# A change to a kernel

A Trainium2 kernel in raw Bass for eight cores. Each change is traced through the code before it is run; then its result is given, and at the end why.

## The inputs

From the reference program:

~~~python
kernel_name = 'mk_seq_preln_d1_jaxref_1024_773b11'
def setup_inputs(seed: int = 0):
    np.random.seed(seed)
    _w = jnp.asarray
    def _L0_attn_setup():
        import jax, jax.numpy as jnp
        import numpy as np
        key = jax.random.key(seed)
        ks = jax.random.split(key, 5)
        B, T, D = (4, 4096, 1024)
        x = jax.random.normal(ks[0], (B, T, D), dtype=jnp.float32)
        Wqkv = jax.random.normal(ks[1], (D, 3 * D), dtype=jnp.float32) * D ** (-0.5)
        bqkv = jax.random.normal(ks[2], (3 * D,), dtype=jnp.float32) * 0.02
        Wout = jax.random.normal(ks[3], (D, D), dtype=jnp.float32) * D ** (-0.5)
        bout = jax.random.normal(ks[4], (D,), dtype=jnp.float32) * 0.02
        return {'x': x, 'Wqkv': Wqkv, 'bqkv': bqkv, 'Wout': Wout, 'bout': bout}
    _L0_attn_in = _L0_attn_setup()
    def _L0_ffn_setup():
        import jax, jax.numpy as jnp
        import numpy as np
        LN_EPS = 1e-05
        def layer_norm(x, g, b):
            mu = jnp.mean(x, axis=-1, keepdims=True)
            var = jnp.mean(jnp.square(x - mu), axis=-1, keepdims=True)
            return (x - mu) * jax.lax.rsqrt(var + LN_EPS) * g + b
        def ternary_quant(w):
            scale = 1.0 / jnp.clip(jnp.mean(jnp.abs(w)), 1e-05)
            wq = jnp.clip(jnp.round(w * scale), -1.0, 1.0) / scale
            return w + jax.lax.stop_gradient(wq - w)
        key = jax.random.key(seed)
        ks = jax.random.split(key, 3)
        dim, hidden = (1024, 4096)
        B, S = (8, 1024)
        x = jax.random.normal(ks[0], (B, S, dim), dtype=jnp.float32)
        w1 = jax.random.normal(ks[1], (hidden, dim), dtype=jnp.float32) * 0.02
        w2 = jax.random.normal(ks[2], (dim, hidden), dtype=jnp.float32) * 0.02
        return {'x': x, 'ln1_g': jnp.ones((dim,), jnp.float32), 'ln1_b': jnp.zeros((dim,), jnp.float32), 'w1': w1, 'b1': jnp.zeros((hidden,), jnp.float32), 'ln2_g': jnp.ones((hidden,), jnp.float32), 'ln2_b': jnp.zeros((hidden,), jnp.float32), 'w2': w2, 'b2': jnp.zeros((dim,), jnp.float32)}
    _L0_ffn_in = _L0_ffn_setup()
    _d = {
        "L0_attn_x": _L0_attn_in["x"],
        "L0_attn_Wqkv": _L0_attn_in["Wqkv"],
        "L0_attn_bqkv": _L0_attn_in["bqkv"],
        "L0_attn_Wout": _L0_attn_in["Wout"],
        "L0_attn_bout": _L0_attn_in["bout"],
        "L0_ffn_ln1_g": _L0_ffn_in["ln1_g"],
        "L0_ffn_ln1_b": _L0_ffn_in["ln1_b"],
        "L0_ffn_w1": _L0_ffn_in["w1"],
        "L0_ffn_b1": _L0_ffn_in["b1"],
        "L0_ffn_ln2_g": _L0_ffn_in["ln2_g"],
        "L0_ffn_ln2_b": _L0_ffn_in["ln2_b"],
        "L0_ffn_w2": _L0_ffn_in["w2"],
        "L0_ffn_b2": _L0_ffn_in["b2"],
    }
    _x0 = _d["L0_attn_x"]
    _d["L0_attn_x"] = jax.random.normal(jax.random.fold_in(jax.random.key(seed), 1), (8, 4096, 1024), dtype=_x0.dtype)
    del _x0
    return _d
~~~

## The kernel

This version passes the check below. Parts that the changes do not touch are left out, as marked.

~~~python
# ... lines 1 to 6 stand in the diff
F32 = mybir.dt.float32
BF16 = mybir.dt.bfloat16
FP8 = mybir.dt.float8e4
I8 = mybir.dt.int8
AF = mybir.ActivationFunctionType
ALU = mybir.AluOpType
AX = mybir.AxisListType
D = 1024
# ... lines 15 to 17 left out
C_BQ = 0
C_G1 = 8
C_B1L = 16
C_B1F = 24
C_G2 = 56
# ... lines 23 to 29 stand in the diff
        self.name = name
        self.n = 0
    def inc(self, inst, k=1):
        inst.then_inc(self.h, k)
        self.n += k
        return inst
def build_program(T):
    NT = T // 128
    NG = NT // 4
    nc = bass.Bass("TRN2", target_bir_lowering=False)
    x_d = nc.dram_tensor("x", [T, D], F32, kind="ExternalInput").ap()
    wqkv_d = nc.dram_tensor("wqkv", [D, E3], F32, kind="ExternalInput").ap()
    wout_d = nc.dram_tensor("wout", [D, D], F32, kind="ExternalInput").ap()
    w1t_d = nc.dram_tensor("w1t", [D, H], F32, kind="ExternalInput").ap()
    w2t_d = nc.dram_tensor("w2t", [H, D], F32, kind="ExternalInput").ap()
    cols_d = nc.dram_tensor("cols", [128, N_COLS], F32, kind="ExternalInput").ap()
    bkv_d = nc.dram_tensor("bkv", [1, 2 * D], F32, kind="ExternalInput").ap()
    bout_d = nc.dram_tensor("bout", [1, D], F32, kind="ExternalInput").ap()
    b2_d = nc.dram_tensor("b2", [1, D], F32, kind="ExternalInput").ap()
    out_d = nc.dram_tensor("out", [T, D], F32, kind="ExternalOutput").ap()
    x2_d = nc.dram_tensor("x2scr", [T, D], F32, kind="Internal").ap()
    zs_d = nc.dram_tensor("zscr", [4 * 128, 8 * 512], BF16, kind="Internal").ap()
    ident_d = nc.inline_tensor(np.eye(128, dtype=np.float32).astype(ml_dtypes.bfloat16))
    sel_np = np.zeros((4, 256), np.float32)
    sel_np[0:2, 0:128] = 1.0
    sel_np[2:4, 128:256] = 1.0
    sel_d = nc.inline_tensor(sel_np)
    es = ExitStack()
    def sb(name, shape, dtype):
# ... lines 59 to 64 stand in the diff
    t1w = sb("t1w", [128, 16 * 512], FP8)
    t2w = sb("t2w", [128, 16 * 512], FP8)
    t3w = sb("t3w", [128, 16 * 512], FP8)
    t4w = sb("t4w", [128, 16 * 512], FP8)
    identb = sb("identb", [128, 128], BF16)
    onesf = sb("onesf", [128, 128], F32)
    cols = sb("cols_sb", [128, N_COLS], F32)
    gb4 = sb("gb4", [128, 128], BF16)
    cst = sb("cst", [128, 4], F32)
    wpart = sb("wpart", [128, 64], F32)
    mc = sb("mc", [128, 12], F32)
# ... lines 76 to 81 left out
    def sbA(name, shape, dtype):
        return esA.enter_context(nc.sbuf_tensor(name, shape, dtype))
    sbA("pad_w1q", [128, NQ1 * 1024], FP8)
    bkvb = sbA("bkvb", [128, 2 * D], F32)
    kb = sbA("kb", [128, D], F32)
    wkv = sbA("wkv", [128, 8 * 2 * D], BF16)
# ... lines 88 to 93 stand in the diff
    with nc.sbuf_tensor("brow", [1, 2 * D], F32) as brow:
        pass
    wst = sbA("wst", [128, 4 * 1024], F32)
    r8 = sbA("r8", [128, 2 * 1024], I8)
    h1 = sbA("h1", [128, 2 * D], BF16)
    acc = sbA("acc", [128, D], F32)
    jk = sbA("jk", [128, D], BF16)
    esA.close()
    esB = ExitStack()
    def sbB(name, shape, dtype):
        return esB.enter_context(nc.sbuf_tensor(name, shape, dtype))
# ... lines 105 to 118 left out
    def sbC(name, shape, dtype):
        return esC.enter_context(nc.sbuf_tensor(name, shape, dtype))
# ... lines 121 to 136 left out
    tps = p1.enter_context(nc.psum_tensor("tps", [128, D], BF16))
    mis = p1.enter_context(nc.psum_tensor("mis", [128, 512], F32))
    kvps = [p1.enter_context(nc.psum_tensor(f"kvps{i}", [128, D], F32)) for i in range(3)]
# ... lines 140 to 142 left out
    p2.enter_context(nc.psum_tensor("pad_mis2", [128, 512], F32))
    q1ps = p2.enter_context(nc.psum_tensor("q1ps", [128, 512], F32))
    zps = p2.enter_context(nc.psum_tensor("zps", [128, 1024], BF16))
    patt = [p2.enter_context(nc.psum_tensor(f"patt{i}", [128, D], F32)) for i in range(2)]
# ... lines 147 to 150 left out
    p3.enter_context(nc.psum_tensor("pad_mis3", [128, 512], F32))
    y1p1 = p3.enter_context(nc.psum_tensor("y1p1", [128, 512], F32))
    y2x = p3.enter_context(nc.psum_tensor("y2x", [128, 512], F32))
    y2p = [p3.enter_context(nc.psum_tensor(f"y2p{i}", [128, D], F32)) for i in range(2)]
# ... lines 155 to 159 left out
    wl = [S(f"wl{i}") for i in range(4)]
# ... lines 161 to 164 left out
    kwl = [S(f"kwl{i}") for i in range(8)]
    vwl = [S(f"vwl{i}") for i in range(8)]
    wql = S("wql"); wol = [S(f"wol{i}") for i in range(2)]
    idl = S("idl"); coll = S("coll"); bkl = S("bkl"); bkm = S("bkm"); bkd = S("bkd"); boutl = S("boutl")
    b2l = S("b2l"); sell = S("sell")
    cini = S("cini"); gbd = S("gbd")
    bnd = S("bnd"); lsd = S("lsd"); h1d = S("h1d"); tpd = S("tpd"); hev = S("hev")
    kvm = S("kvm"); kve = S("kve"); knd = S("knd"); pd = S("pd"); acd = S("acd")
    wca = S("wca"); mrd = S("mrd"); mmm = S("mmm"); msc = S("msc"); q1d = S("q1d")
    kvf = S("kvf"); kvr = S("kvr")
    qmm = S("qmm"); qrd = S("qrd"); nad = S("nad"); qnm = S("qnm"); qns = S("qns")
    atm = S("atm"); xbd = S("xbd"); x2d = S("x2d"); rsd = S("rsd"); r2d = S("r2d"); z1d = S("z1d"); zpm = S("zpm")
    zev = S("zev"); q2d = S("q2d")
    y1d = S("y1d"); gld = S("gld"); sqd = S("sqd"); aqd = S("aqd"); h4d = S("h4d"); asd = S("asd")
    smm = S("smm"); vr2 = S("vr2"); sd2 = S("sd2"); y2d = S("y2d"); od = S("od")
    zst = [S(f"zst{i}") for i in range(4)]
# ... lines 181 to 202 stand in the diff
    assert 3 * (NT - 2) >= NH
    def w1_src(i):
        c, qd = i // 4, i % 4
        return w1t_d[c * 128:(c + 1) * 128, qd * 1024:(qd + 1) * 1024]
    def w2_src(r):
# ... lines 208 to 211 left out
    def wslot(s):
        return wst[:, s * 1024:(s + 1) * 1024]
    def w2slot(h):
        return wst2[:, (h % 3) * 512:(h % 3 + 1) * 512]
    def half_src(h):
        if h < N1H:
            i, hh = NQ1 + h // 2, h % 2
            return w1_src(i)[:, hh * 512:(hh + 1) * 512]
        r, hh = (h - N1H) // 2, h % 2
        return w2_src(r)[:, hh * 512:(hh + 1) * 512]
    def half_dst(h):
        if h < N1H:
            i, hh = NQ1 + h // 2, h % 2
            return w1_dst(i)[:, hh * 512:(hh + 1) * 512]
# ... lines 226 to 244 left out
        if s == 0 and 2 <= e < 6:
            return patt[(e - 2) // 2][:, (e % 2) * 512:(e % 2 + 1) * 512]
        return qps[e % 2][:, :]
    kv_order = ([(j, 0) for j in range(NK)] + [(j, 1) for j in range(NK)]
                + [(j, v) for j in range(NK, NT) for v in range(2)])
# ... lines 250 to 255 stand in the diff
        return z1T[:, slot * 4096:(slot + 1) * 4096]
    def ztile(n):
        zg = zgroup(n // 4).rearrange("p (c t) -> p c t", c=8)
        return zg[:, :, (n % 4) * 128:(n % 4 + 1) * 128]
    def zblock(n, c):
        o = (n // 4) * 4096 + c * 512 + (n % 4) * 128
        return z1T[:, o:o + 128]
    def zmoving(slot, c):
        return z1T[:, slot * 4096 + c * 512:slot * 4096 + (c + 1) * 512]
    def w2blk(r, hh):
        o = hh * 16384 + r * 512
# ... lines 267 to 309 left out
    with es, nc.Block() as block:
        @block.sync
        def _(sy):
            def load_x(n):
                xl[n % 4].inc(sy.dma_start(out=xslot(n), in_=rows(x_d, n % NT)), 16)
            def store_z(g):
                sy.wait_ge(zev.h, 4 * g + 4)
                zst[g - 4].inc(sy.dma_start(out=zs_d[(g - 4) * 128:(g - 3) * 128, :],
# ... lines 318 to 331 stand in the diff
                sy.wait_ge(z1d.h, t + 1)
                load_x(NT + t + 4)
                if t % 4 == 1 and 4 <= t // 4 - 1 < 7:
                    store_z(t // 4 - 1)
            for k in range(4):
                sy.wait_ge(x2s[k].h, 16 * (NT // 4))
            sy.wait_ge(z1d.h, NT)
            for t in range(4):
                x2l[t].inc(sy.dma_start(out=x2slot(t), in_=rows(x2_d, t)), 16)
            sy.wait_ge(zpm.h, NT)
            sell.inc(sy.dma_start(out=selb[:, :], in_=sel_d.ap()), 16)
            b2l.inc(sy.dma_start(out=beta2b[:, :], in_=b2_d.broadcast_to([128, D])), 16)
            store_z(6)
            store_z(7)
            for k, t in enumerate(stores):
                sy.wait_ge(od.h, k + 1)
                ost[t % 4].inc(sy.dma_start(out=rows(out_d, t), in_=x2slot(t)), 16)
                if t + 4 < NT:
                    sy.wait_ge(ost[t % 4].h, 16 * (t // 4 + 1))
                    x2l[t % 4].inc(sy.dma_start(out=x2slot(t), in_=rows(x2_d, t + 4)), 16)
                g = k // 4
                if k % 4 == 3 and 1 <= g < 5:
                    sy.wait_ge(y1d.h, 32 * (g + 2))
                    sy.wait_ge(zst[g - 1].h, 16)
                    zld[g - 1].inc(sy.dma_start(out=zgroup(zslot(g + 3)),
                                                in_=zs_d[(g - 1) * 128:g * 128, :]), 16)
            for k in range(4):
                sy.wait_ge(ost[k].h, 16 * (NT // 4))
        @block.gpsimd
        def _(gp):
            for c in range(8):
                kwl[c].inc(gp.dma_start(out=wkv[:, c * 2 * D:c * 2 * D + D],
                                        in_=wqkv_d[c * 128:(c + 1) * 128, D:2 * D]), 16)
            for c in range(8):
                vwl[c].inc(gp.dma_start(out=wkv[:, c * 2 * D + D:(c + 1) * 2 * D],
                                        in_=wqkv_d[c * 128:(c + 1) * 128, 2 * D:3 * D]), 16)
            acd.inc(gp.memset(acc[:, :], 0.0))
# ... lines 369 to 384 stand in the diff
            accumulate(NT - 1)
            gp.wait_ge(acd.h, NT + 1)
            for c in range(6, 8):
                wol[1].inc(gp.dma_start(out=wout[:, c * D:(c + 1) * D],
                                        in_=wout_d[c * 128:(c + 1) * 128, :]), 16)
            def xb(t):
                n = NT + t
                if t == 0:
                    gp.wait_ge(boutl.h, 16)
                gp.wait_ge(xl[n % 4].h, 16 * (n // 4 + 1))
                xbd.inc(gp.tensor_tensor(out=xslot(n), in0=xslot(n), in1=boutb[:, :],
                                         op=ALU.add))
            def norm_add(s, e):
                gp.wait_ge(qrd.h, 8 * s + e + 1)
                b = sq[:, (e % 2) * 512:(e % 2 + 1) * 512]
                if e == 0:
                    if s >= 1:
                        gp.wait_ge(qnm.h, s)
                    nad.inc(gp.tensor_copy(out=nacc[:, :], in_=b))
                else:
                    gp.wait_ge(nad.h, 8 * s + e)
                    nad.inc(gp.tensor_tensor(out=nacc[:, :], in0=nacc[:, :], in1=b,
# ... lines 407 to 418 left out
            for g in range(NG):
                for m in range(32):
                    k = 32 * g + m
                    gp.wait_ge(sqd.h, k + 1)
                    a = accq[:, (g % 2) * 512:(g % 2 + 1) * 512]
                    b = sqb[:, (m % 2) * 512:(m % 2 + 1) * 512]
                    if m == 0:
                        if g >= 2:
                            gp.wait_ge(smm.h, g - 1)
                        aqd.inc(gp.tensor_copy(out=a, in_=b))
                    else:
                        gp.wait_ge(aqd.h, k)
                        aqd.inc(gp.tensor_tensor(out=a, in0=a, in1=b, op=ALU.add))
                if g == 0:
                    gp.wait_ge(cbd.h, 2)
                for t in range(4) if g == 0 else ():
                    gp.wait_ge(x2l[t % 4].h, 16 * (t // 4 + 1))
                    xb2.inc(gp.tensor_tensor(out=x2slot(t), in0=x2slot(t),
                                             in1=beta2b[:, :], op=ALU.add))
        @block.scalar
        def _(sc):
            idl.inc(sc.dma_start(out=identb[:, :], in_=ident_d.ap()), 16)
            bkl.inc(sc.dma_start(out=brow[:, :], in_=bkv_d), 16)
            coll.inc(sc.dma_start(out=cols[:, :], in_=cols_d), 16)
            def ln_std(n, tile_scale, tile_bias):
                st = stA[:, (n % 4) * 16:(n % 4 + 1) * 16]
# ... lines 445 to 472 stand in the diff
                if n >= 2:
                    sc.wait_ge(tpd.h, n - 1)
                h1d.inc(sc.activation(out=h1[:, (n % 2) * D:(n % 2 + 1) * D], in_=xslot(n),
                                      func=AF.Identity, scale=st[:, 15:16],
                                      bias=st[:, 13:14]))
            def k_norm(j):
                ks = kst[:, (j % 4) * 3:(j % 4 + 1) * 3]
                sc.wait_ge(kve.h, kv_pos[j, 0] + 1)
                sc.activation(out=jk[:, :], in_=kbuf(j), func=AF.Square,
# ... lines 482 to 511 stand in the diff
            def round2(h):
                sc.wait_ge(w2l[h % 3].h, 16 * (h // 3 + 1))
                if h == N1H:
                    sc.wait_ge(msc.h, 2)
                if h >= 2:
                    sc.wait_ge(q2d.h, h - 1)
                k = 1 if h < N1H else 3
                r2d.inc(sc.activation(out=r82[:, (h % 2) * 512:(h % 2 + 1) * 512],
                                      in_=w2slot(h), func=AF.Identity,
                                      scale=mc[:, k:k + 1], bias=cst[:, 2:3]))
# ... lines 522 to 524 left out
            def q_chunk(s, e):
                sc.wait_ge(qmm.h, 8 * s + e + 1)
                ps = qpsum(s, e)
                src = ps
# ... lines 529 to 533 left out
                if s % 2 == 1:
                    src = ps.rearrange("p (r k) -> p r k", r=4)
                sc.activation(out=qchunk(s, e), in_=src, func=AF.Identity,
                              scale=kvc[:, e:e + 1], bias=kvc[:, 8 + e:9 + e])
                if s >= 1 or e >= 2:
                    sc.wait_ge(nad.h, 8 * s + e - 1)
                qrd.inc(sc.activation(out=sq[:, (e % 2) * 512:(e % 2 + 1) * 512],
                                      in_=ps, func=AF.Square,
                                      bias=cols[:, C_BQ + e:C_BQ + e + 1]))
            def z1_norm(t):
# ... lines 544 to 549 left out
                z1d.inc(sc.activation(out=z1[:, (t % 2) * D:(t % 2 + 1) * D],
                                      in_=xslot(NT + t), func=AF.Identity,
                                      scale=st[:, 15:16], bias=st[:, 13:14]))
            def store_x2(t):
                x2s[t % 4].inc(sc.dma_start(out=rows(x2_d, t), in_=xslot(NT + t)), 16)
            sc.wait_ge(wca.h, NW)
            sc.wait_ge(q1d.h, NQ1)
# ... lines 557 to 561 left out
            for t in range(NT):
# ... lines 563 to 567 left out
                if t >= 1:
                    ln_std(NT + t - 1, 1.0 + EPS, cst[:, 1:2])
# ... lines 570 to 574 left out
                if i == 0:
                    sc.wait_ge(qnm.h, s + 1)
                    qns.inc(sc.activation(out=qst[:, (s % 2) * 8:(s % 2) * 8 + 4],
                                          in_=mis[:, 16:20], func=AF.Sqrt))
# ... lines 579 to 584 left out
            ln_std(2 * NT - 1, 1.0 + EPS, cst[:, 1:2])
# ... lines 586 to 597 left out
            for g in range(NG):
                for m in range(32):
# ... lines 600 to 603 left out
                    gld.inc(sc.activation(out=h4r[:, (m % 4) * 512:(m % 4 + 1) * 512],
                                          in_=y1p[m % 2][:, :], func=AF.Gelu,
                                          scale=mc[:, 0:1],
                                          bias=cols[:, C_B1F + m:C_B1F + m + 1]))
# ... lines 608 to 613 left out
                if g + 1 < NG:
                    sc.drain()
                    sc.activation(out=kst[:, 0:1], in_=cst[:, 2:3], func=AF.Gelu,
                                  bias=cst[:, 2:3])
        @block.tensor
        def _(te):
            def transposes(j):
                te.wait_ge(h1d.h, j + 1)
                if j >= 1:
                    te.wait_ge(hev.h, j)
                hs = h1[:, (j % 2) * D:(j % 2 + 1) * D]
                for c in range(8):
                    mm = te.transpose(out=tps[:, c * 128:(c + 1) * 128],
# ... lines 627 to 678 stand in the diff
                    te.wait_ge(wql.h, 16 * 8)
                if k == 1:
                    te.wait_ge(kve.h, 2 * NT)
                if k >= 8:
                    te.wait_ge(qrd.h, k - 1)
                elif k >= 6:
                    te.wait_ge(qrd.h, k - 5)
                for c in range(8):
                    mm = te.matmul(out=qpsum(s, e),
# ... lines 688 to 690 left out
                qmm.inc(mm)
            def column_sums(r0, r1):
                for r in range(r0, r1):
# ... lines 694 to 697 left out
                    for hh in range(2):
                        mm = te.matmul(out=qps[hh][0:4, :],
                                       lhsT=gb4[:, r * 4:(r + 1) * 4],
                                       rhs=w2blk(r, hh),
                                       start=(r == 0), stop=(r == 31))
                if r1 == 32:
                    csm.inc(mm)
            def z_transposes(t):
# ... lines 706 to 709 left out
                for c in range(8):
                    mm = te.transpose(out=zps[:, c * 128:(c + 1) * 128],
                                      in_=zs[:, c * 128:(c + 1) * 128],
                                      identity=identb[:, :])
                zpm.inc(mm)
            def query_norms(s):
                te.wait_ge(nad.h, 8 * s + 8)
                for k in range(4):
                    mm = te.matmul(out=mis[:, 16 + k:17 + k],
                                   lhsT=nacc[:, k * 128:(k + 1) * 128],
                                   rhs=onesf[:, 0:1], start=True, stop=True)
                qnm.inc(mm)
            def attn(s, i):
# ... lines 723 to 729 left out
                for c in range(8):
# ... lines 731 to 736 left out
                    for hh in range(2):
                        mm = te.matmul(out=patt[t % 2][:, hh * 512:(hh + 1) * 512],
                                       lhsT=qblock(s, c, i),
                                       rhs=wout[:, c * D + hh * 512:c * D + (hh + 1) * 512],
                                       start=(c == 0), stop=(c == 7))
                atm.inc(mm)
            for e in range(6):
                q_mm(0, e)
            te.wait_ge(acd.h, NT + 1)
            te.wait_ge(msc.h, 2)
            for e in range(8):
                mm = te.matmul(out=mis[:, 8 + e:9 + e], lhsT=acc[:, e * 128:(e + 1) * 128],
                               rhs=onesf[:, 0:1], start=True, stop=True)
            kvf.inc(mm)
# ... lines 751 to 764 left out
            def y1_mm(g, m):
# ... lines 766 to 770 left out
                if k == 0:
                    te.wait_ge(q1d.h, NQ1)
# ... lines 773 to 776 left out
                for c in range(8):
                    mm = te.matmul(out=y1p[m % 2][:, :],
# ... lines 779 to 781 left out
                y1d.inc(mm)
            def product(g, p, u):
                if p == 1:
                    if g == 1:
                        te.wait_ge(od.h, 4)
                    else:
                        te.wait_ge(y2r.h, rd_of(g - 1, 7, u))
                    te.wait_ge(h4d.h, 32 * g + 16)
                elif p == 2:
                    if g >= 2:
                        te.wait_ge(y2r.h, rd_of(g - 1, 3, u))
                    te.wait_ge(h4d.h, 32 * g + 32)
                elif p in (6, 7, 5, 3):
                    before = {6: 1, 7: 6, 5: 2, 3: 5}[p]
                    te.wait_ge(ssd.h, 4 * (g - 1) + {5: 1, 6: 2, 7: 3, 3: 4}[p])
                    te.wait_ge(y2r.h, rd_of(g, before, u))
                if g == 1 and p in (4, 6, 5, 7):
                    te.wait_ge(td.h, {5: 1, 7: 2, 6: 3, 4: 4}[p])
                for r in range(16):
                    mm = te.matmul(out=pbank(p, u), lhsT=left(p, r, u), rhs=right(p, r),
                                   start=(r == 0 and p in (1, 2, 4, 5)),
                                   stop=(r == 15), skip_group_check=True)
                y2d.inc(mm)
            def statistics(g):
                te.wait_ge(aqd.h, 32 * g + 32)
                te.wait_ge(asd.h, 32 * g + 32)
                for i in range(4):
                    te.matmul(out=mis[:, 24 + i:25 + i],
                              lhsT=accs[:, (g % 2) * 512 + i * 128:(g % 2) * 512 + (i + 1) * 128],
                              rhs=onesf[:, 0:1], start=True, stop=True)
                    mm = te.matmul(out=mis[:, 28 + i:29 + i],
                                   lhsT=accq[:, (g % 2) * 512 + i * 128:(g % 2) * 512 + (i + 1) * 128],
                                   rhs=onesf[:, 0:1], start=True, stop=True)
                smm.inc(mm)
            def y2_mm(g, i):
# ... lines 817 to 821 left out
                for m in range(32):
                    if i == 0:
                        te.wait_ge(h4d.h, 32 * g + m + 1)
                    for hh in range(2):
                        mm = te.matmul(out=y2p[t % 2][:, hh * 512:(hh + 1) * 512],
                                       lhsT=h4T[:, m * 512 + i * 128:m * 512 + (i + 1) * 128],
                                       rhs=w2blk(m, hh),
                                       start=(m == 0), stop=(m == 31))
                y2d.inc(mm)
            for g in range(NG):
                for m in range(32):
# ... lines 833 to 835 left out
                    if g == 0 and m == 8:
                        te.wait_ge(x2d.h, NT)
                        te.wait_ge(sell.h, 16)
                        for part in range(2):
                            for hh in range(2):
                                mm = te.matmul(out=y2p[1 - part][:, hh * 512:(hh + 1) * 512],
                                               lhsT=selb[0:4, part * 128:(part + 1) * 128],
                                               rhs=rowsb[0:4, hh * 512:(hh + 1) * 512],
                                               start=True, stop=True)
                            bcm.inc(mm)
# ... lines 846 to 851 left out
                for p, u in pseq:
                    product(g, p, u)
# ... lines 854 to 856 left out
        def _(dv):
            dv.memset(onesf[:, :], 1.0)
            dv.memset(cst[:, 0:1], EPS)
            dv.memset(cst[:, 1:2], EPS * EPS)
            dv.memset(cst[:, 2:3], 0.0)
            cini.inc(dv.drain())
            def stats(n):
# ... lines 864 to 867 left out
                dv.drain()
                bnd.inc(dv.bn_aggr(out=st[:, 12:14], in_=st[:, 0:12]))
            def rstd(n):
                st = stA[:, (n % 4) * 16:(n % 4 + 1) * 16]
                dv.wait_ge(lsd.h, n + 1)
                dv.reciprocal(out=st[:, 15:16], in_=st[:, 14:15])
                dv.drain()
                rsd.inc(dv.scalar_tensor_tensor(out=st[:, 13:14], in0=st[:, 12:13],
                                                scalar=-1.0, in1=st[:, 15:16],
                                                op0=ALU.mult, op1=ALU.mult))
            def stats_a1(n):
# ... lines 879 to 896 stand in the diff
                kve.inc(dv.tensor_tensor(out=kbuf(j), in0=kvps[idx % 3][:, :],
                                         in1=bkvb[:, 0:D], op=ALU.add))
# ... lines 899 to 915 stand in the diff
                    if j == at:
                        dv.wait_ge(wca.h, last + 1)
                        mrd.inc(dv.reduce_sum(out=mc[:, 8 + w:9 + w],
                                              in_=wpart[:, 32 * w:32 * w + 32], axis=AX.X))
                    if j == at + 2 or (j == NT and at + 2 == NT):
                        dv.wait_ge(mmm.h, w + 1)
                        dv.tensor_scalar(out=mc[:, 2 * w:2 * w + 1], in0=mis[:, w:w + 1],
                                         scalar1=1.0 / (H * D), scalar2=EPS,
                                         op0=ALU.mult, op1=ALU.max)
                        dv.drain()
                        msc.inc(dv.reciprocal(out=mc[:, 2 * w + 1:2 * w + 2],
                                              in_=mc[:, 2 * w:2 * w + 1]))
                        dv.drain()
# ... lines 929 to 941 stand in the diff
                if j + 3 < NT:
# ... lines 943 to 950 stand in the diff
                    dv.wait_ge(coll.h, 16)
                    g3 = gb4[:, :].rearrange("p (r k) -> p r k", k=4)
                    for k0, c0 in ((0, C_G2), (2, C_B2L)):
                        src = cols[:, c0:c0 + 32]
                        dv.tensor_copy(out=g3[:, :, k0], in_=src)
                        dv.drain()
                        last = dv.tensor_tensor(out=g3[:, :, k0 + 1], in0=src,
                                                in1=g3[:, :, k0], op=ALU.subtract)
                    gbd.inc(last)
# ... lines 960 to 966 stand in the diff
                dv.wait_ge(r2d.h, h + 1)
                if h == N1H:
                    dv.wait_ge(kvm.h, 2 * NT)
                q2d.inc(dv.tensor_scalar(out=half_dst(h),
# ... lines 971 to 973 left out
            def z_evac(t):
                dv.wait_ge(zpm.h, t + 1)
                for c in range(8):
                    last = dv.tensor_scalar(
                        out=zblock(t, c),
# ... lines 979 to 983 left out
            def residual(s, i):
# ... lines 985 to 991 left out
                dv.drain()
            dv.wait_ge(kvf.h, 1)
            dv.tensor_copy(out=kvc[:, 0:8], in_=mis[:, 8:16])
            dv.drain()
            kvr.inc(dv.tensor_tensor(out=kvc[:, 8:16], in0=kvc[:, 0:8],
                                     in1=cols[:, C_BQ:C_BQ + 8], op=ALU.mult))
            for t in range(NT):
                s, i = t // 4, t % 4
                if i == 0:
# ... lines 1001 to 1003 left out
                    dv.drain()
                if t == NT - 1:
                    dv.wait_ge(csm.h, 1)
                    for hh in range(2):
                        rwd.inc(dv.tensor_copy(out=rowsb[0:4, hh * 512:(hh + 1) * 512],
                                               in_=qps[hh][0:4, :]))
# ... lines 1010 to 1015 left out
                rstd(NT + t)
# ... lines 1017 to 1035 left out
            def tail(g, i):
# ... lines 1037 to 1043 left out
                dv.drain()
# ... lines 1045 to 1047 left out
            def weight_sum(out, in0, in1):
# ... lines 1049 to 1053 left out
                dv.drain()
            def moments(g):
                sv = sB[:, (g % 2) * 32:(g % 2 + 1) * 32]
                dv.wait_ge(smm.h, g + 1)
                dv.tensor_scalar(out=sv[:, 0:4], in0=mis[:, 24:28], scalar1=1.0 / H,
                                 scalar2=None, op0=ALU.mult)
                dv.tensor_scalar(out=sv[:, 4:8], in0=mis[:, 28:32], scalar1=1.0 / H,
                                 scalar2=EPS, op0=ALU.mult, op1=ALU.add)
                dv.drain()
                dv.tensor_tensor(out=sv[:, 8:12], in0=sv[:, 0:4], in1=sv[:, 0:4],
                                 op=ALU.mult)
                dv.drain()
                vr2.inc(dv.tensor_tensor(out=sv[:, 12:16], in0=sv[:, 4:8], in1=sv[:, 8:12],
                                         op=ALU.subtract))
            def factors(g):
# ... lines 1069 to 1071 left out
                dv.drain()
                dv.tensor_scalar(out=sv[:, 24:28], in0=sv[:, 20:24], scalar1=mc[:, 2:3],
# ... lines 1074 to 1076 left out
                dv.drain()
            def constants(g, i):
# ... lines 1079 to 1083 left out
                dv.drain()
                dv.tensor_tensor(out=xs, in0=xs, in1=beta2b[:, :], op=ALU.add)
                dv.drain()
            def add_product(g, p, u):
                dv.wait_ge(y2d.h, y2_done(g - 1) + pseq.index((p, u)) + 1)
                for i, hh in reads[p, u]:
# ... lines 1090 to 1092 left out
                    xs = x2slot(i)[:, hh * 512:(hh + 1) * 512]
# ... lines 1094 to 1098 left out
                if p in (7, 3):
                    od.inc(dv.drain())
                else:
                    dv.drain()
            for g in range(NG):
                for m in range(32):
# ... lines 1105 to 1107 left out
                    if g == 0 and m == 9:
                        dv.wait_ge(bcm.h, 1)
                        cbd.inc(dv.tensor_scalar(out=cs2b[:, :], in0=y2p[1][:, :],
                                                 scalar1=mc[:, 2:3], scalar2=None,
# ... lines 1112 to 1114 left out
                        cbd.inc(dv.scalar_tensor_tensor(out=beta2b[:, :], in0=y2p[0][:, :],
                                                        scalar=mc[:, 2:3], in1=beta2b[:, :],
# ... lines 1117 to 1131 left out
                dv.drain()
                ssd.inc(dv.tensor_tensor(out=s3d(s1t), in0=hq(0, 1), in1=hq(1, 1), op=ALU.add))
                dv.drain()
# ... lines 1135 to 1155 left out
def _shard_inputs(inputs):
    def f32(name):
        return np.asarray(inputs[name], dtype=np.float32)
    def col(v):
        return v.reshape(-1, 128).T
# ... lines 1161 to 1165 left out
    common = {
        "wqkv": np.ascontiguousarray(f32("L0_attn_Wqkv")),
        "wout": np.ascontiguousarray(f32("L0_attn_Wout")),
        "w1t": np.ascontiguousarray(f32("L0_ffn_w1").T),
        "w2t": np.ascontiguousarray(f32("L0_ffn_w2").T),
# ... lines 1171 to 1176 left out
    for b in range(x.shape[0]):
        m = {"x": np.ascontiguousarray(x[b])}
        m.update(common)
        per_core.append(m)
    return per_core
def kernel(**inputs):
    per_core = _shard_inputs(inputs)
    T = per_core[0]["x"].shape[0]
    nc = build_program(T)
    res = run_bass_kernel_spmd(nc, per_core, core_ids=list(range(len(per_core))))
    return np.stack([r["out"] for r in res.results], axis=0)
~~~

## The check

Each version is built for the chip and then run in the instruction-level simulator with its race detector on. The run must end, and the outputs must be finite and agree with the reference within bounds. A version can fail by a data race, a semaphore race, a deadlock, NaN or inf, wrong values, a read of memory that it has not written, or a refusal by the build. The simulator fills memory that was never written with NaN and refuses most reads of bytes that still belong to an earlier tile.

## Change 1, to the kernel above

~~~diff
--- before.py
+++ after.py
@@ -1,6 +1,7 @@
 import numpy as np
 import ml_dtypes
 from contextlib import ExitStack
+from itertools import islice
 import concourse.bass as bass
 import concourse.mybir as mybir
 from concourse.bass_utils import run_bass_kernel_spmd
@@ -23,7 +24,7 @@
 C_B2L = 88
 N_COLS = 120
 NQ1 = 20
-NK = 4
+NK = 3
 class Sem:
     def __init__(self, nc, es, name):
         self.h = es.enter_context(nc.semaphore(name))
@@ -59,6 +60,8 @@
         return es.enter_context(nc.sbuf_tensor(name, shape, dtype))
     with nc.sbuf_tensor("z1T", [128, 8 * T], BF16) as z1T:
         pass
+    with nc.sbuf_tensor("hold_z", [128, 4 * T], F32) as hold_z:
+        pass
     s1t = sb("s1t", [128, 16 * 256], BF16)
     s2t = sb("s2t", [128, 16 * 256], BF16)
     sb("pad_z23", [128, 2 * 8 * 512], BF16)
@@ -88,6 +91,8 @@
     with nc.sbuf_tensor("kb4", [128, 4 * D], F32) as kb4:
         pass
     wq = sbA("wq", [128, 8 * D], BF16)
+    with nc.sbuf_tensor("hold_o", [128, 3 * D], F32) as hold_o:
+        pass
     sbA("pad_wout", [128, 6 * D], BF16)
     vb = sbA("vb", [128, D], F32)
     xr = sbA("xr", [128, 4 * D], F32)
@@ -181,22 +186,42 @@
     zld = [S(f"zld{i}") for i in range(4)]
     td = S("td"); ssd = S("ssd"); y2r = S("y2r")
     xb2 = S("xb2"); csm = S("csm"); rwd = S("rwd"); bcm = S("bcm"); cbd = S("cbd")
-    wseq = [("m1", i) for i in range(32)] + [("m2", i) for i in range(18)]
-    for i in range(14):
-        wseq.append(("q1", i))
-        wseq.append(("m2", 18 + i))
-    wseq += [("q1", i) for i in range(14, NQ1)]
+    holds = ([kb4[:, q * D:(q + 1) * D] for q in range(4)]
+             + [hold_o[:, q * D:(q + 1) * D] for q in range(3)]
+             + [hold_z[:, (12 + q) * D:(13 + q) * D] for q in range(4)])
+    NHELD = len(holds)
+    held_at = {NQ1 - NHELD + q: holds[q] for q in range(NHELD)}
+    held = list(held_at)
+    rounds = held[7:] + held[:7]
+    wseq = ([("m1", i) for i in range(32) if i not in held_at] + [("m1", i) for i in held]
+            + [("m2", i) for i in range(12)])
+    m2s = iter(range(12, 32))
+    q1s = iter(range(NQ1 - NHELD))
+    for k in range(NHELD):
+        wseq += [("h1", rounds[k])] + [("m2", i) for i in islice(m2s, 2)]
+        if k % 2 == 1:
+            wseq.append(("q1", next(q1s)))
+    wseq += [("m2", i) for i in m2s] + [("q1", i) for i in q1s]
     NW = len(wseq)
-    wstep = [j for j in range(NK, NT) for _ in range(3)]
-    assert len(wstep) == NW
+    wstep = [min(NK + i // 3, NT - 1) for i in range(NW)]
     of_step = [[i for i in range(NW) if wstep[i] == j] for j in range(NT)]
+    wload = [i for i in range(NW) if wseq[i][0] != "h1"]
+    load_of = {i: n for n, i in enumerate(wload)}
+    ring_of = {}
+    for i in wload:
+        if not (wseq[i][0] == "m1" and wseq[i][1] in held_at):
+            ring_of[i] = len(ring_of) % 4
+    round_seq = [i for i, w in enumerate(wseq) if w[0] in ("q1", "h1")]
+    round_no = {i: n for n, i in enumerate(round_seq)}
+    round_pos = {w[1]: i for i, w in enumerate(wseq) if w[0] in ("q1", "h1")}
     m1_last = max(i for i, w in enumerate(wseq) if w[0] == "m1")
     m2_last = max(i for i, w in enumerate(wseq) if w[0] == "m2")
-    q1_first = min(i for i, w in enumerate(wseq) if w[0] == "q1")
-    q1_load = {w[1]: i for i, w in enumerate(wseq) if w[0] == "q1"}
     STEP_M1 = wstep[m1_last] + 1
     STEP_M2 = wstep[m2_last] + 1
-    assert wstep[q1_first] >= STEP_M1 + 3 and STEP_M2 + 1 < NT
+    assert sorted(round_pos) == list(range(NQ1)) and sum(w[0] == "m2" for w in wseq) == 32
+    assert wstep[round_seq[0]] >= STEP_M1 + 3 and STEP_M2 + 1 < NT
+    def held_done(*buffers):
+        return max(round_pos[held[b]] for b in buffers) + 1
     N1H = 2 * (32 - NQ1)
     NH = N1H + 2 * 32
     halves = [list(range(3 * t, min(3 * t + 3, NH))) for t in range(NT)]
@@ -250,6 +275,8 @@
     kv_pos = {x: i for i, x in enumerate(kv_order)}
     def kbuf(j):
         return kb4[:, j * D:(j + 1) * D] if j < NK else kb[:, :]
+    def vbuf(j):
+        return kb4[:, 3 * D:4 * D] if j == 1 else vb[:, :]
     def zslot(g):
         return g if g < 4 else 2 + g % 2
     def zgroup(slot):
@@ -318,14 +345,13 @@
                                             in_=zgroup(g)), 16)
             load_x(0)
             load_x(1)
-            sy.wait_ge(kwl[2].h, 16)
             load_x(2)
-            sy.wait_ge(kwl[5].h, 16)
+            sy.wait_ge(kwl[6].h, 16)
             load_x(3)
             for j in range(NT):
                 sy.wait_ge(h1d.h, j + 1)
                 if j < 4:
-                    sy.wait_ge((kwl[7], vwl[2], vwl[4], vwl[6])[j].h, 16)
+                    sy.wait_ge((vwl[1], vwl[3], vwl[5], vwl[7])[j].h, 16)
                 load_x(j + 4)
             for t in range(NT - 4):
                 sy.wait_ge(x2s[t % 4].h, 16 * (t // 4 + 1))
@@ -369,16 +395,18 @@
             def accumulate(u):
                 gp.wait_ge(pd.h, u + 1)
                 gp.wait_ge(acd.h, u + 1)
-                acd.inc(gp.tensor_tensor(out=acc[:, :], in0=acc[:, :], in1=vb[:, :],
+                acd.inc(gp.tensor_tensor(out=acc[:, :], in0=acc[:, :], in1=vbuf(u),
                                          op=ALU.add))
             for j in range(NT):
                 if j >= 1:
                     accumulate(j - 1)
-                if j == 12:
+                if j == 23:
+                    gp.wait_ge(wca.h, held_done(0, 1, 2, 3))
                     for c in range(8):
                         wql.inc(gp.dma_start(out=wq[:, c * D:(c + 1) * D],
                                              in_=wqkv_d[c * 128:(c + 1) * 128, 0:D]), 16)
-                if j == 20:
+                if j == 28:
+                    gp.wait_ge(wca.h, held_done(4, 5, 6))
                     for c in range(6):
                         wol[0].inc(gp.dma_start(out=wout[:, c * D:(c + 1) * D],
                                                 in_=wout_d[c * 128:(c + 1) * 128, :]), 16)
@@ -445,28 +473,44 @@
                 sc.wait_ge(bnd.h, n + 1)
                 lsd.inc(sc.activation(out=st[:, 14:15], in_=st[:, 13:14], func=AF.Sqrt,
                                       scale=tile_scale, bias=tile_bias))
-            def load_w(i):
+            def wplace(i):
+                return wslot(ring_of[i]) if i in ring_of else held_at[wseq[i][1]]
+            def load_w(n):
+                i = wload[n]
                 kind, ch = wseq[i]
                 src = w2_src(ch) if kind == "m2" else w1_src(ch)
-                wl[i % 4].inc(sc.dma_start(out=wslot(i % 4), in_=src), 16)
+                if kind == "m1" and ch == held[0]:
+                    sc.wait_ge(pd.h, NK)
+                    sc.wait_ge(acd.h, 3)
+                wl[n % 4].inc(sc.dma_start(out=wplace(i), in_=src), 16)
             def consume(i):
                 kind, ch = wseq[i]
-                sc.wait_ge(wl[i % 4].h, 16 * (i // 4 + 1))
-                if kind == "q1":
-                    if ch == 0:
+                if kind != "h1":
+                    n = load_of[i]
+                    sc.wait_ge(wl[n % 4].h, 16 * (n // 4 + 1))
+                if kind in ("q1", "h1"):
+                    r = round_no[i]
+                    if r == 0:
                         sc.wait_ge(msc.h, 1)
-                    if ch >= 2:
-                        sc.wait_ge(q1d.h, ch - 1)
-                    wca.inc(sc.activation(out=r8[:, (ch % 2) * 1024:(ch % 2 + 1) * 1024],
-                                          in_=wslot(i % 4), func=AF.Identity,
+                    if r >= 2:
+                        sc.wait_ge(q1d.h, r - 1)
+                    wca.inc(sc.activation(out=r8[:, (r % 2) * 1024:(r % 2 + 1) * 1024],
+                                          in_=held_at[ch] if kind == "h1" else wplace(i),
+                                          func=AF.Identity,
                                           scale=mc[:, 1:2], bias=cst[:, 2:3]))
                 else:
                     col = ch if kind == "m1" else 32 + ch
-                    wca.inc(sc.activation(out=wslot(i % 4), in_=wslot(i % 4), func=AF.Abs,
+                    junk = wplace(i)
+                    if i not in ring_of:
+                        junk = jk[:, :]
+                        sc.drain()
+                    wca.inc(sc.activation(out=junk, in_=wplace(i), func=AF.Abs,
                                           accum_out=wpart[:, col:col + 1]))
-                if i >= 1 and i + 3 < NW:
-                    sc.wait_ge(wca.h, i)
-                    load_w(i + 3)
+                    if i not in ring_of:
+                        sc.drain()
+                if kind != "h1" and n >= 1 and n + 3 < len(wload):
+                    sc.wait_ge(wca.h, wload[n - 1] + 1)
+                    load_w(n + 3)
             def h1_norm(n):
                 st = stA[:, (n % 4) * 16:(n % 4 + 1) * 16]
                 sc.wait_ge(rsd.h, n + 1)
@@ -482,30 +526,33 @@
                               accum_out=ks[:, 0:1])
                 sc.drain()
                 knd.inc(sc.activation(out=ks[:, 1:2], in_=ks[:, 0:1], func=AF.Sqrt))
+            def bias_evac(v):
+                sc.wait_ge(bkm.h, 1)
+                bkd.inc(sc.activation(out=bkvb[:, v * D:(v + 1) * D], in_=kvps[v + 1][:, :],
+                                      func=AF.Identity, bias=cst[:, 2:3]))
             sc.wait_ge(cini.h, 1)
-            for n in range(2):
+            for n in range(3):
                 ln_std(n, 1.0, cst[:, 0:1])
                 h1_norm(n)
-            sc.wait_ge(bkm.h, 1)
-            for v in range(2):
-                bkd.inc(sc.activation(out=bkvb[:, v * D:(v + 1) * D], in_=kvps[v + 1][:, :],
-                                      func=AF.Identity, bias=cst[:, 2:3]))
-            ln_std(2, 1.0, cst[:, 0:1])
-            h1_norm(2)
-            for j in range(NT):
-                mine = of_step[j]
-                if j == NK:
-                    sc.wait_ge(vwl[7].h, 16)
-                    for i in range(4):
-                        load_w(i)
-                if mine:
-                    consume(mine[0])
+                if n < 2:
+                    bias_evac(n)
+            for u in range(NK):
+                k_norm(u)
+            for n in range(3, 5):
+                ln_std(n, 1.0, cst[:, 0:1])
+                h1_norm(n)
+            sc.wait_ge(vwl[6].h, 16)
+            for n in range(4):
+                load_w(n)
+            ln_std(5, 1.0, cst[:, 0:1])
+            h1_norm(5)
+            for j in range(NK, NT):
                 if j + 3 < NT:
                     ln_std(j + 3, 1.0, cst[:, 0:1])
                 k_norm(j)
                 if j + 3 < NT:
                     h1_norm(j + 3)
-                for i in mine[1:]:
+                for i in of_step[j]:
                     consume(i)
             def load_w2(h):
                 w2l[h % 3].inc(sc.dma_start(out=w2slot(h), in_=half_src(h)), 16)
@@ -627,52 +674,67 @@
                                       in_=hs[:, c * 128:(c + 1) * 128],
                                       identity=identb[:, :])
                 tpd.inc(mm)
+            def kv_part(j, v, c):
+                ps = kvps[kv_pos[j, v] % 3]
+                for hh in range(2):
+                    w0 = c * 2 * D + v * D + hh * 512
+                    mm = te.matmul(out=ps[:, hh * 512:(hh + 1) * 512],
+                                   lhsT=zblock(j, c),
+                                   rhs=wkv[:, w0:w0 + 512],
+                                   start=(c == 0), stop=(c == 7))
+                return mm
             def kv_mm(j, v):
-                idx = kv_pos[j, v]
                 if v == 0:
                     te.wait_ge(hev.h, j + 1)
-                if 1 <= idx < 3:
-                    te.wait_ge(bkd.h, idx)
-                if idx >= 3:
-                    te.wait_ge(kve.h, idx - 2)
-                wls = vwl if v else kwl
-                ps = kvps[idx % 3]
+                te.wait_ge(kve.h, kv_pos[j, v] - 2)
                 for c in range(8):
-                    if j == 0:
-                        te.wait_ge(wls[c].h, 16)
-                    for hh in range(2):
-                        w0 = c * 2 * D + v * D + hh * 512
-                        mm = te.matmul(out=ps[:, hh * 512:(hh + 1) * 512],
-                                       lhsT=zblock(j, c),
-                                       rhs=wkv[:, w0:w0 + 512],
-                                       start=(c == 0), stop=(c == 7))
+                    mm = kv_part(j, v, c)
                 kvm.inc(mm)
-            te.wait_ge(idl.h, 16)
-            transposes(0)
+            def scale_sums(w):
+                te.wait_ge(mrd.h, w + 1)
+                mmm.inc(te.matmul(out=mis[:, w:w + 1], lhsT=onesf[:, :], rhs=mc[:, 8 + w:9 + w],
+                                  start=True, stop=True))
             te.wait_ge(bkl.h, 16)
+            te.wait_ge(cini.h, 1)
             for k in range(4):
                 mm = te.matmul(out=kvps[1 + k // 2][:, (k % 2) * 512:(k % 2 + 1) * 512],
                                lhsT=onesf[0:1, :], rhs=brow[0:1, k * 512:(k + 1) * 512],
                                start=True, stop=True)
             bkm.inc(mm)
-            transposes(1)
-            for j in range(NT):
-                if j == NK:
-                    for u in range(NK):
-                        kv_mm(u, 1)
+            te.wait_ge(idl.h, 16)
+            for u in range(NK):
+                transposes(u)
+                te.wait_ge(hev.h, u + 1)
+                if u >= 1:
+                    te.wait_ge(bkd.h, u)
+                for c in range(2):
+                    te.wait_ge(kwl[c].h, 16)
+                    kv_part(u, 0, c)
+            for c in range(2, 8):
+                te.wait_ge(kwl[c].h, 16)
+                for u in range(NK):
+                    mm = kv_part(u, 0, c)
+                    if c == 7:
+                        kvm.inc(mm)
+            for c in range(8):
+                te.wait_ge(vwl[c].h, 16)
+                for u in range(NK):
+                    if c == 0:
+                        te.wait_ge(kve.h, u + 1)
+                    mm = kv_part(u, 1, c)
+                    if c == 7:
+                        kvm.inc(mm)
+                if c in (3, 6):
+                    transposes(NK + c // 6)
+            for j in range(NK, NT):
                 kv_mm(j, 0)
                 if j + 2 < NT:
                     transposes(j + 2)
                 if j == STEP_M1 + 1:
-                    te.wait_ge(mrd.h, 1)
-                    mmm.inc(te.matmul(out=mis[:, 0:1], lhsT=onesf[:, :], rhs=mc[:, 8:9],
-                                      start=True, stop=True))
+                    scale_sums(0)
                 if j == STEP_M2 + 1:
-                    te.wait_ge(mrd.h, 2)
-                    mmm.inc(te.matmul(out=mis[:, 1:2], lhsT=onesf[:, :], rhs=mc[:, 9:10],
-                                      start=True, stop=True))
-                if j >= NK:
-                    kv_mm(j, 1)
+                    scale_sums(1)
+                kv_mm(j, 1)
             def q_mm(s, e):
                 k = 8 * s + e
                 if k == 0:
@@ -879,18 +941,26 @@
                 dv.wait_ge(xl[n % 4].h, 16 * (n // 4 + 1))
                 stats(n)
             def clip1(q):
-                dv.wait_ge(wca.h, q1_load[q] + 1)
+                i = round_pos[q]
+                r = round_no[i]
+                dv.wait_ge(wca.h, i + 1)
                 q1d.inc(dv.tensor_scalar(out=w1_dst(q),
-                                         in0=r8[:, (q % 2) * 1024:(q % 2 + 1) * 1024],
+                                         in0=r8[:, (r % 2) * 1024:(r % 2 + 1) * 1024],
                                          scalar1=1.0, scalar2=-1.0, op0=ALU.min,
                                          op1=ALU.max, saturate=False))
             def evac_t(n):
                 dv.wait_ge(tpd.h, n + 1)
+                if n == 24:
+                    dv.wait_ge(wca.h, held_done(7, 8))
+                if n == 28:
+                    dv.wait_ge(wca.h, held_done(9, 10))
                 hev.inc(dv.tensor_copy(out=ztile(n),
                                        in_=tps[:, :].rearrange("p (c t) -> p c t", c=8)))
             def evac_k(j):
                 idx = kv_pos[j, 0]
                 dv.wait_ge(kvm.h, idx + 1)
+                if j == 0:
+                    dv.wait_ge(bkd.h, 1)
                 if j > NK:
                     dv.wait_ge(knd.h, j)
                     dv.wait_ge(pd.h, j)
@@ -899,17 +969,19 @@
             def evac_v(j):
                 idx = kv_pos[j, 1]
                 dv.wait_ge(kvm.h, idx + 1)
-                if j >= 1:
-                    dv.wait_ge(acd.h, j + 1)
-                kve.inc(dv.tensor_tensor(out=vb[:, :], in0=kvps[idx % 3][:, :],
+                if j == 0:
+                    dv.wait_ge(bkd.h, 2)
+                if j >= 2:
+                    dv.wait_ge(acd.h, (j if j == 2 else j + 1))
+                kve.inc(dv.tensor_tensor(out=vbuf(j), in0=kvps[idx % 3][:, :],
                                          in1=bkvb[:, D:2 * D], op=ALU.add))
             def product(j):
                 ks = kst[:, (j % 4) * 3:(j % 4 + 1) * 3]
                 dv.wait_ge(knd.h, j + 1)
                 dv.reciprocal(out=ks[:, 2:3], in_=ks[:, 1:2])
                 dv.drain()
-                pd.inc(dv.scalar_tensor_tensor(out=vb[:, :], in0=kbuf(j),
-                                               scalar=ks[:, 2:3], in1=vb[:, :],
+                pd.inc(dv.scalar_tensor_tensor(out=vbuf(j), in0=kbuf(j),
+                                               scalar=ks[:, 2:3], in1=vbuf(j),
                                                op0=ALU.mult, op1=ALU.mult))
             def means(j):
                 for w, at, last in ((0, STEP_M1, m1_last), (1, STEP_M2, m2_last)):
@@ -929,13 +1001,25 @@
             for n in range(3):
                 stats_a1(n)
                 rstd(n)
-            evac_t(0)
-            evac_t(1)
-            dv.wait_ge(bkd.h, 2)
-            for j in range(NT):
-                for u in range(NK) if j == NK else range(j - 1, j) if j > NK else ():
-                    evac_v(u)
-                    product(u)
+                evac_t(n)
+            for u in range(NK):
+                evac_k(u)
+            for n in range(3, 5):
+                stats_a1(n)
+                rstd(n)
+                evac_t(n)
+            evac_v(0)
+            product(0)
+            evac_v(1)
+            product(1)
+            stats_a1(5)
+            evac_v(2)
+            product(2)
+            rstd(5)
+            for j in range(NK, NT):
+                if j > NK:
+                    evac_v(j - 1)
+                    product(j - 1)
                 if j + 3 < NT:
                     stats_a1(j + 3)
                 evac_k(j)
@@ -943,8 +1027,8 @@
                     rstd(j + 3)
                 if j + 2 < NT:
                     evac_t(j + 2)
-                for i in (of_step[j - 1] if j >= 1 else []):
-                    if wseq[i][0] == "q1":
+                for i in of_step[j - 1]:
+                    if i in round_no:
                         clip1(wseq[i][1])
                 means(j)
                 if j == 4:
@@ -960,7 +1044,7 @@
             evac_v(NT - 1)
             product(NT - 1)
             for i in of_step[NT - 1]:
-                if wseq[i][0] == "q1":
+                if i in round_no:
                     clip1(wseq[i][1])
             means(NT)
             def clip2(h):
~~~

### Trace

1. Diff in order.
 - `islice` import; `NK` 4 to 3.
 - `hold_z` is opened where `z1T` was, `hold_o` where `pad_wout` goes.
 - `wseq`, `wstep`, `wload`, `ring_of`, `round_seq`, `round_pos` and `held_done` replace the old lists.
 - `vbuf(1)` is the fourth row of `kb4`.
 - Sync: the `load_x` gates move to `kwl[6]` and odd `vwl`.
 - Pool: `accumulate` reads `vbuf`; the `wq` loads move to `j == 23` and the `wout` loads to `j == 28`, each behind a `wca` wait.
 - Scalar: `load_w` and `consume` know held chunks; `bias_evac` and the prologue are reordered.
 - Tensor: `kv_part` interleaves three tiles; bias matmuls come first.
 - Vector: `clip1` uses round numbers, `evac_t` has waits at 24 and 28, `evac_v` has new `acd` waits, and the prologue is reordered.

2. Sizes. T=4096, so NT=32. `NHELD` = 4+3+4 = 11; `held_at` keys are 9..19. `wseq` starts with 21 ring m1 (0..20), 11 held m1 (21..31) and 12 m2 (32..43). Then k=0: h1 at 44; k=1: 47, with q1 at 50; k=2: 51; k=3: 54, q1 at 57; k=4: 58; k=5: 61, q1 at 64; k=6: 65; k=7: 68, q1 at 71; k=8: 72; k=9: 75, q1 at 78; k=10: 79; four q1 at 80..83. NW=84. m2 uses 12 + 20 = 32, its last at 77.

3. Do the asserts hold? `m1_last`=31 has wstep 3+10=13, STEP_M1=14. Item 44 has wstep 17, and 17 >= 17. `m2_last`=77 has wstep 28, STEP_M2=29, and 30 < 32. The build asserts pass.

4. Do the held buffers alias live data? `hold_z[:, 12D:]` begins at byte 49152. A z group is 4096 bf16, 8 KiB, so buffers 7 and 8 are group 6 (tiles 24..27) and buffers 9 and 10 are group 7. `rounds` puts 7..10 first: `held_done(7, 8)` = 48, `held_done(9, 10)` = 55. `if n == 24: dv.wait_ge(wca.h, held_done(7, 8))` guards the overwrite. evac_t(24) runs at Vector step 22, and item 47 belongs to Scalar step 18, so this wait is reachable.

5. Is `kb4` free when the first held load (item 21) lands? Its readers are product(0..2) and accumulate(1) through `vbuf(1)`. `sc.wait_ge(pd.h, NK)` covers the products, and `sc.wait_ge(acd.h, 3)` means the memset plus accumulate(0) and (1). The load is issued after item 18, in step 9. Covered.

6. Can the load ring overwrite a live slot? Load n+3 follows `sc.wait_ge(wca.h, wload[n - 1] + 1)`; a ring slot repeats after four ring loads, so the slot's previous load is number n-1 or earlier. Each `wl[n % 4]` has only one load in flight. The Trainium skill's DMA page warns of two in-flight DMAs sharing a semaphore; that does not occur here.

7. Prologue PSUM. `kvps[1]` and `kvps[2]` first hold the bias. Tile u=1 waits `bkd` 1 and u=2 waits 2, matching `kvps[v + 1]`. The V parts wait `kve` u+1 before reusing bank u, and each accumulation has its own banks, so interleaving c across u does not clear another group's bits. kv_mm(3,0) has index 6 and waits kve 4, met by evac_v(0).

8. Prologue order. The Scalar engine does norms 0..2, with the two bias copies after norms 0 and 1, then k_norm 0..2, norms 3 and 4, loads, norm 5. Tensor transposes(3) and (4) come after V chunks 3 and 6. Vector takes evac_t(3) and (4) before evac_v(0). evac_v(2) waits acd 2, which accumulate(0) supplies after product(0). No cycle appears here.

9. Now the moved `wq` loads. On Pool:
 `if j >= 1: accumulate(j - 1)`, then `if j == 23: gp.wait_ge(wca.h, held_done(0, 1, 2, 3))`.
 Buffers 0..3 are held[0..3], rounded at k=4..7, positions 58, 61, 65, 68. So the wait is for wca 69. Pool has then issued accumulate(0..22), and acd can reach 1+23 = 24. accumulate(23) stands after this wait in Pool's stream.

10. When does wca reach 69? Every `consume` increments it once, in order, so item 68 must be done. Its wstep is 3 + 68//3 = 25, and `of_step[25]` = 66, 67, 68. In the Scalar loop, step 25 runs `k_norm(j)` before `for i in of_step[j]: consume(i)`. After step 24, wca is 66.

11. Can Scalar get past k_norm(25)? It has `sc.wait_ge(kve.h, kv_pos[j, 0] + 1)`. With NK=3 the first six positions are the prologue, and (25,0) is 6 + 2*22 = 50, so kve 51 is needed. evac_v(24) supplies the 50th increment and evac_k(25) the 51st. Vector's step 25 starts with `evac_v(j - 1)`, that is evac_v(24), before `evac_k(j)`.

12. Can evac_v(24) run? `if j >= 2: dv.wait_ge(acd.h, (j if j == 2 else j + 1))` asks for acd 25. Only accumulate(23) raises acd from 24 to 25, and Pool issues it at j=24, behind the wca 69 wait. The ring is Pool (wca 69), Scalar (kve 51), Vector (acd 25), Pool again. No other engine increments acd, kve or wca.

13. Is the index arithmetic off by one anywhere? evac_v(23) needs acd 24, which is available, so Vector finishes step 24 and Scalar finishes step 24 with item 65. Item 68 lies three items beyond. A Pool wait at step j can be met by Scalar items up to step j+1: 24 here, while 25 is asked for.

14. The `wout` wait for comparison: `held_done(4, 5, 6)` = 80, item 79 in step 29, waited for at Pool j=28 with acd 29. evac_v(28) needs 29, so Scalar step 29 could be reached. That wait closes; only the one at 23 does not.

15. Remaining places. `vbuf(1)` lets evac_v(2) ask only for acd 2, since `vb` was last read by accumulate(0). `clip1` reads r8 by r % 2, matching the writer, and `q1d` waits r-1. In means, mmm for weight 1 is made at Tensor step 30 and used at Vector step 31. The held m1 items write `jk` between drains.

16. Weighing: the holds, ring and PSUM reuse are ordered by the lines quoted. The cycle of steps 9 to 12 follows from static counts, holds on any schedule, and arises before the end of the K/V phase. The forecast is that the kernel stops with Pool, Scalar and Vector waiting on each other.

Verdict before the run: it deadlocks (chance of passing: 4 in 100).

### Result

The version deadlocked.

~~~text
DeadlockException: Deadlock detected!
simulate(): machine quiescent with 5 timeline(s) still parked — deadlock:
  Core 0: PL waits for ACT, ACT waits for DVE, DVE waits for PL.
  Core 0: PL is stuck at I-449 (EventSemaphore, just before kernel.py:406): wca (Sem162) is 66 and must be >= 69. ACT I-2063 (Activation, kernel.py:507) would add 1, but comes 10 instructions after I-2053, where ACT is stuck; 17 more instructions would add to it.
  Core 0: ACT is stuck at I-2053 (EventSemaphore, just before kernel.py:474): bnd (Sem152) is 28 and must be >= 29. DVE I-12856 (BNStatsAggregate, kernel.py:931) would add 1, but comes 10 instructions after I-12846, where DVE is stuck; 35 more instructions would add to it.
  Core 0: DVE is stuck at I-12846 (EventSemaphore, just before kernel.py:976): acd (Sem161) is 24 and must be >= 25. PL I-460 (TensorTensor, kernel.py:398) would add 1, but comes 11 instructions after I-449, where PL is stuck; 8 more instructions would add to it.
  Core 0: PE is stuck at I-5905 (EventSemaphore, just before kernel.py:681): kve (Sem158) is 49 and must be >= 50. DVE I-12847 (TensorTensor, kernel.py:976) would add 1, but comes 1 instruction after I-12846, where DVE is stuck; 14 more instructions would add to it.
  Core 0: SP is stuck at I-113 (EventSemaphore, just before kernel.py:341): h1d (Sem154) is 28 and must be >= 29. ACT I-2061 (Activation, kernel.py:519) would add 1, but comes 8 instructions after I-2053, where ACT is stuck; 3 more instructions would add to it.
~~~

## Trying a fix

Steps 9 to 13 found it: PL holds at wca 66 of 69, DVE at acd 24 of 25. ACT parks slightly earlier than step 11 says, on bnd 28 of 29. The wait must stand after `accumulate(23)`; Pool step 24 is the first such place.

~~~diff
--- before.py
+++ after.py
@@ -401,5 +401,5 @@
                 if j >= 1:
                     accumulate(j - 1)
-                if j == 23:
+                if j == 24:
                     gp.wait_ge(wca.h, held_done(0, 1, 2, 3))
                     for c in range(8):
~~~

At Pool step 24 acd is already 25, so evac_v(24) and Vector step 25 run, Scalar reaches item 68 and wca becomes 69. Item 68 needs the clip of item 64, which Vector step 25 supplies. The wait at Pool step 28 counts out likewise. The remaining risk is a race or a wait in the later phases that the stop hid; the held buffers still look ordered before the weight loads. Chance of passing: 87 in 100.

The patched version passed the check.

The run shows no second fault behind the stop: the loads behind both Pool waits complete, the wait at `j == 28` closes, and no race shows in the later phases; the patched version was not run on a chip. The patch cures the fault. All eleven held chunks and the round order stay; only the `wq` loads are issued one Pool step later. No other place needs mending.

## Why change 1 failed

The rule comes from the code: in-order engine streams and fixed semaphore counts. A wait inside Pool's loop may ask only for increments that Scalar and Vector can make without an `accumulate` issued after it. Item 68 falls in Scalar step 25, and all of that step lies behind evac_v(24), so Pool must first issue accumulate(23).

The passing kernel has the `acd` wait too, but loaded `wq` at `if j == 12:` with no `wca` wait.

A chip would hang too: the counts hold on any schedule, and the Trainium skill's hang page lists unsatisfiable waits as a cause.

The trace in hindsight. The forecast was right. Steps 9, 10, 12 and 13 decided it.

Step 12 has one wrong link: "Scalar (kve 51)". Scalar stops earlier in step 25, at ln_std(28), which needs `bnd` 29. The supplier, stats_a1(28), also stands behind evac_v(24) on Vector, so the ring and its root are unchanged. Step 11's kve 51 is the right count for k_norm(25), but that wait is not reached.

Step 14's reading that the `wout` wait closes agrees with the recount (80, step 29, `acd` 29). The first run stops before it; the patched version keeps that wait at `j == 28` and passes, which bears the reading out.

Step 5's list of `kb4` readers is incomplete: k_norm(0..2) on Scalar reads it too, through `kbuf(j)`. product(u) waits for the `knd` count that k_norm(u) gives, so the `pd` wait covers these reads and the step's conclusion stands.

To carry over. When a wait on another engine's counter is added inside an in-order loop, find the instruction that makes the count, and check that nothing in front of it, in earlier steps or in its own, needs anything issued after the wait. Here a Pool wait at step j could be met only by Scalar items up to step j+1.
